# A change to a kernel

A Trainium2 kernel in raw Bass. Each change is traced through the code before it is run; then its result is given, and at the end why.

## The inputs

From the reference program:

~~~python
kernel_name = 'mk_cond_seq_d4_seqx_r4_11be6b'
~~~

The reference program's inputs, by name, type and shape:

~~~text
x: float32 [16, 256, 288]
cond_1152: float32 [16, 288]
L0_cond_P: float32 [288, 64]
L0_cond_W: float32 [2016, 288]
L0_cond_b: float32 [2016]
L1_cond_W_qkv: float32 [288, 864]
L1_cond_b_qkv: float32 [864]
L1_cond_W_proj: float32 [288, 288]
L1_cond_b_proj: float32 [288]
L1_cond_W_fc1: float32 [288, 1152]
L1_cond_b_fc1: float32 [1152]
L1_cond_W_fc2: float32 [1152, 288]
L1_cond_b_fc2: float32 [288]
L1_cond_W_ada: float32 [288, 1728]
L1_cond_b_ada: float32 [1728]
L2_cond_qkv_w: float32 [288, 864]
L2_cond_qkv_b: float32 [864]
L2_cond_out_w: float32 [288, 288]
L2_cond_out_b: float32 [288]
L2_cond_w1: float32 [288, 1152]
L2_cond_b1: float32 [1152]
L2_cond_w2: float32 [1152, 288]
L2_cond_b2: float32 [288]
L2_cond_ada_w: float32 [288, 1728]
L2_cond_ada_b: float32 [1728]
L3_cond_w_qkv: float32 [288, 864]
L3_cond_b_qkv: float32 [864]
L3_cond_w_proj: float32 [288, 288]
L3_cond_b_proj: float32 [288]
L3_cond_w_fc1: float32 [288, 1152]
L3_cond_b_fc1: float32 [1152]
L3_cond_w_fc2: float32 [1152, 288]
L3_cond_b_fc2: float32 [288]
L3_cond_w_ada: float32 [288, 1728]
L3_cond_b_ada: float32 [1728]
~~~

## The kernel

This version passes the check below. Parts that the changes do not touch are left out, as marked.

~~~python
from contextlib import ExitStack
import concourse.bass as bass
from concourse import mybir
F32 = mybir.dt.float32
F32R = mybir.dt.float32r
ALU = mybir.AluOpType
ACT = mybir.ActivationFunctionType
AX = mybir.AxisListType
P = 128
B, T, C = 16, 256, 288
R = 64
L = 3
H = 16
HD = C // H
KC, NCH = 96, 3
FF = 4 * C
# ... lines 17 to 21 left out
STACK_LOW = slice(R, KC + 1)
# ... lines 23 to 25 left out
NG = H // 4
NF = FF // P
# ... lines 28 to 30 left out
IN_COLS = V_START + C
# ... lines 32 to 34 left out
def rotation_setup(nc, dram, keep):
    mods, u_twice, g_rot = keep["mods"], keep["u_twice"], keep["g_rot"]
    ident = keep["ident"]
    with ExitStack() as ctx:
        def sb(name, shape, dt=F32):
            return ctx.enter_context(nc.sbuf_tensor(name, shape, dt))
        def sem(name):
            return ctx.enter_context(nc.semaphore(name))
        cond = sb("cond", [KC, NCH, B])
        silu_c = sb("silu_c", [KC + 1, NCH, B])
        w_ada = sb("w_ada", [KC + 1, L, NCH, ADA])
        gates = sb("gates", [B, L, 2 * C])
        w_rot = sb("w_rot", [KC + 1, NCH, R * R])
# ... lines 48 to 60 left out
        p_nat = sb("p_nat", [KC, NCH, R])
# ... lines 62 to 81 left out
        s_wada = [sem(f"s_wada{l}") for l in range(L)]
        s_bada = [sem(f"s_bada{l}") for l in range(L)]
# ... lines 84 to 137 left out
        def _(sp):
# ... lines 139 to 144 left out
            for n in range(4):
                part = slice(n * 1024, (n + 1) * 1024)
                sp.dma_start(w_rot[0:KC, :, part], dram["w_rot"][0:KC, :, part]).then_inc(s_wrot[n], 16)
            sp.dma_start(w_rot[KC:KC + 1, NCH - 1, :], dram["w_rot"][KC:KC + 1, NCH - 1, :]).then_inc(s_brot, 16)
            for l in range(L):
                sp.dma_start(w_ada[0:KC, l, :, :], dram["w_ada"][l, 0:KC]).then_inc(s_wada[l], 16)
                sp.dma_start(w_ada[KC:KC + 1, l, NCH - 1, :], dram["w_ada"][l, KC:KC + 1, NCH - 1, :])\
# ... lines 152 to 158 left out
            sp.wait_ge(s_gates, 2 * L)
# ... lines 160 to 162 left out
        def _(act):
# ... lines 164 to 189 left out
            for _ in elimination(act, step, skew=skew):
                pass
        @block.tensor
        def _(pe):
            mm = nc.tensor.matmul
            pe.wait_ge(s_p, 32)
            for c in range(NCH):
                last = mm(ps_a[0:R, 0, 0:R], p_nat[:, c, :], p_nat[:, c, :], start=c == 0, stop=c == NCH - 1)
# ... lines 198 to 216 left out
            def skew(n, parity):
                pe.wait_ge(s_rot_out, n + 1)
                for c in range(NCH):
                    k = KC + (c == NCH - 1)
                    last = mm(ps_b[0:B, parity, :], silu_c[0:k, c, :], w_rot[0:k, c, bass.ds(n * 512, 512)],
                              start=c == 0, stop=c == NCH - 1)
# ... lines 223 to 230 left out
            def modulation(l, outputs):
# ... lines 232 to 237 left out
                for n in outputs:
                    src, width = n // 3 * MOD_WIDTH + n % 3 * P, (P, P, KC)[n % 3]
                    for c in range(NCH):
                        k = KC + (c == NCH - 1)
                        mm(ada_ps[0:width, 0, n * B:(n + 1) * B], w_ada[0:k, l, c, src:src + width],
                           silu_c[0:k, c, :], start=c == 0, stop=c == NCH - 1)
            def gate_rows(l):
                for n in range(2):
                    src = GATE_START + n * C
                    for c in range(NCH):
                        k = KC + (c == NCH - 1)
                        last = mm(ada_ps[0:B, n, 192:192 + C], silu_c[0:k, c, :], w_ada[0:k, l, c, src:src + C],
                                  start=c == 0, stop=c == NCH - 1)
# ... lines 251 to 278 left out
            for c in range(NCH):
# ... lines 280 to 289 left out
        def _(dve):
# ... lines 291 to 318 left out
            def top_steps(j, parity):
# ... lines 320 to 328 left out
                V.tensor_scalar(c[5], c[3], norm, alpha, ALU.subtract, ALU.subtract).then_inc(s_top, 1)
                V.tensor_scalar(beta, c[3], norm, None, ALU.subtract).then_inc(s_top, 1)
# ... lines 331 to 350 left out
            for _ in gram_steps(0, 0):
                pass
            def square(r, n):
                dve.wait_ge(s_sq_ps, NPAIR * r + n + 1)
                for m, part in ((e_mat, slice(0, P)), (f_mat, slice(P, 2 * P))):
# ... lines 356 to 360 left out
            def modulation_out(l):
                dve.wait_ge(s_ada_ps, l + 1)
                out = ada_ps[:, 0, 0:12 * B].rearrange("p (k c b) -> p k c b", c=3, b=B)
                here = slice(l * B, (l + 1) * B)
                for rows, c in ((slice(0, P), slice(0, 2)), (slice(0, KC), slice(2, 3))):
                    for k in range(2):
                        V.tensor_copy(mods[rows, k, c, here], out[rows, k, c, :]).then_inc(s_ada_out, 1)
                    for k in range(2, 4):
                        V.tensor_scalar(mods[rows, k, c, here], out[rows, k, c, :], 1.0, None,
# ... lines 370 to 375 left out
            for half in range(2):
                h = slice(half * R, (half + 1) * R)
# ... lines 378 to 406 left out
            scaled_sum(f_mat, even[:, :, :], 0.5, blocks(ps_a), ALU.subtract).then_inc(s_sq, 2 * NPAIR)
# ... lines 408 to 424 left out
            u_ps = ps_a[0:KC, 0, 0:NCH * R].rearrange("p (c r) -> p c r", r=R)
# ... lines 426 to 431 left out
def apply_rotation(nc, dram, keep):
    ident, u_twice, g_rot = keep["ident"], keep["u_twice"], keep["g_rot"]
    with ExitStack() as ctx:
        def sb(name, shape, dt=F32):
            return ctx.enter_context(nc.sbuf_tensor(name, shape, dt))
        def sem(name):
            return ctx.enter_context(nc.semaphore(name))
        AHEAD = 4
        x_in = sb("r_x", [P, AHEAD, 2, C])
        x_t = sb("r_xt", [KC, 2, NCH, T])
# ... lines 442 to 465 left out
        def follows(m, k, n):
            return not isinstance(m, int) or AHEAD * m + k + n < B
        @block.sync
        def _(sp):
# ... lines 470 to 481 left out
        def _(act):
# ... lines 483 to 505 left out
        def _(pe):
            pe.sem_inc(s_d_ps, PRE_D)
            def transposes(m, k, ahead):
                slot, turn = (k + ahead) % AHEAD, (k + ahead) // AHEAD
                pe.wait_ge(s_x[slot], 16 * (m + turn) + 16)
                for c in range(NCH):
# ... lines 512 to 516 left out
            def into_subspace(i, k):
                pe.wait_ge(s_xt, 2 * i + 2)
                for c in range(NCH):
                    last = nc.tensor.matmul(z_ps[:, k % 2, 0:T], u_twice[:, c, :], x_t[:, k % 2, c, :],
                                            start=c == 0, stop=c == NCH - 1)
# ... lines 522 to 542 left out
        def _(dve):
# ... lines 544 to 559 left out
def layers(nc, dram, keep):
    dram["sum_scratch"] = nc.dram_tensor("sum_scratch", (4, 2 * 512), F32, kind="Internal").ap()
    ident, mods = keep["ident"], keep["mods"]
    with ExitStack() as ctx:
        def sb(name, shape, dt=F32):
            return ctx.enter_context(nc.sbuf_tensor(name, shape, dt))
        def sem(name):
            return ctx.enter_context(nc.semaphore(name))
        SLOTS = 3
        w_in = [sb(f"w_in{i}", [P, 3 - i, IN_COLS], F32R) for i in range(2)]
        w_out = [sb(f"w_out{i}", [P, NG, C], F32R) for i in range(2)]
        w_up = [sb(f"w_up{i}", [P, 3 - i, FF], F32R) for i in range(2)]
        w_down = [sb(f"w_down{i}", [P, NF, C], F32R) for i in range(2)]
        b_down = sb("b_down", [P, C], F32R)
        staging = sb("staging", [P, SLOTS, 3 * C])
# ... lines 575 to 593 left out
        k_stack = sb("k_stack", [P, H // 2, 2, T], F32R)
        v_sb = sb("v_sb", [P, 2, H, 32])
# ... lines 596 to 605 left out
        scores = [ctx.enter_context(nc.psum_tensor(f"scores{i}", [P, 2, 2, T], F32)) for i in range(2)]
        pv_ps = ctx.enter_context(nc.psum_tensor("pv_ps", [P, 512], F32))
        mlp2_ps = ctx.enter_context(nc.psum_tensor("mlp2_ps", [P, 512], F32))
        att_ps = ctx.enter_context(nc.psum_tensor("att_ps", [P, 512], F32))
        mlp_ps = ctx.enter_context(nc.psum_tensor("mlp_ps", [P, 512], F32))
        qk_bank = (att_ps, mlp_ps, att_ps)
        token_bank = (mlp_ps, mlp2_ps)
        up_bank = (mlp_ps, mlp2_ps)
        s_init = sem("s_init")
        s_kinit = sem("s_kinit")
        s_half = sem("s_half")
# ... lines 617 to 622 stand in the diff
        s_gate_f = sem("s_gate_f")
        s_stats = [sem("s_stats_a"), sem("s_stats_m")]
        s_var = [sem("s_var_a"), sem("s_var_m")]
        s_rstd = [sem("s_rstd_a"), sem("s_rstd_m")]
        s_pow = [sem("s_pow_a"), sem("s_pow_m")]
        s_xhat_a = sem("s_xhat_a")
        s_xhat_m = sem("s_xhat_m")
        s_tr_a = sem("s_tr_a")
        s_tr_m = sem("s_tr_m")
        s_h_a = sem("s_h_a")
        s_h_m = sem("s_h_m")
# ... lines 634 to 642 left out
        s_v_ps = sem("s_v_ps")
# ... lines 644 to 667 left out
        s_down = sem("s_down")
# ... lines 669 to 674 left out
        PRE_EXP, PRE_PV, G_PRE, PRE2, PRE = 2, 2, 2, 2, 1
# ... lines 676 to 678 left out
        def piece(name, high, low, low_rows, view, rows, cols):
            return dict(name=name, high=high, low=low, low_rows=low_rows, view=view, rows=rows, cols=cols)
        def chunks(name, pair, c, cols):
            if c < 2:
                return piece(name, pair[0][:, c, cols], pair[1][:, c, cols], slice(0, P), (slice(0, P), c, cols), P,
                             cols.stop - cols.start)
            stack = pair[0][0:STACK, 2, cols]
            return piece(name, stack, stack, STACK_LOW, (slice(0, STACK), 2, cols), STACK, cols.stop - cols.start)
        def groups(name, pair, n, size):
            g = slice(size * n, size * n + size)
            return piece(name, pair[0][:, g, :], pair[1][:, g, :], slice(0, P), (slice(0, P), g, slice(0, C)), P, size * C)
        pieces = [chunks("w_in", w_in, c, slice(0, IN_COLS)) for c in range(NCH)]
# ... lines 691 to 702 stand in the diff
            return part.rearrange("p (a c) -> p a c", c=C) if p["name"] in ("w_out", "w_down") else part
        def qkv_order(tile, rows_as_given):
            qk_part = tile[:, 0:2 * C if rows_as_given else V_START]
            if rows_as_given:
                pairs = qk_part.rearrange("p (b c) -> p b c", c=PAIR)
                return [pairs[:, 0:5, :], pairs[:, 8:13, :], pairs[:, 5:7, :], pairs[:, 13:16, :],
                        pairs[:, 7, :].rearrange("p (a c) -> p a c", c=HD), tile[:, 2 * C:3 * C]]
            tiles = qk_part.rearrange("p (m c) -> p m c", c=QK_ROWS)
            return [tiles[:, 0:5, 0:PAIR], tiles[:, 0:5, PAIR:2 * PAIR], tiles[:, 0:2, 2 * PAIR:3 * PAIR],
                    tiles[:, 2:5, 2 * PAIR:3 * PAIR], tiles[:, 0:2, 3 * PAIR:QK_ROWS], tile[:, V_START:IN_COLS]]
        def conversion(n, rows):
            p = pieces[n]
            if p["name"] != "w_in":
                return [(p["high"][rows], p["low"][rows], staged(n)[rows])]
            return list(zip(qkv_order(p["high"][rows], False), qkv_order(p["low"][rows], False),
                            qkv_order(staged(n)[rows], True)))
        def whole_run(engine, prologue, half_step, epilogue):
            prologue()
            half_step(0, 0)
            with engine.Fori(0, L - 1) as l:
# ... lines 723 to 728 left out
            half_step(L - 1, 1)
            with engine.Fori(2, B - 2) as b:
                half_step(L - 1, b)
            half_step(L - 1, B - 2)
            half_step(L - 1, B - 1)
            epilogue()
        def neighbours(l, b):
            start = isinstance(l, int) and isinstance(b, int) and l == 0 and b == 0
            final = isinstance(l, int) and isinstance(b, int) and l == L - 1
            return not start, not (final and b >= B - 1), not (final and b >= B - 2)
        def at(b, n):
            return isinstance(b, int) and b == n
        @block.sync
        def _(sp):
# ... lines 743 to 754 left out
            def into_stack(j, part, src, rows, units, signal):
                sp.dma_start(q_stack[PAIR * j:PAIR * j + PAIR, units, :].bitcast(F32),
                             qk[part][rows, src, :].bitcast(F32)).then_inc(signal, 16)
            def head_into_stack(j, par, part, src, row, units, signal, key=True):
                dest = slice(PAIR * j + HD * par, PAIR * j + HD * par + HD)
                stack = k_stack[dest, units, par, :] if key else q_stack[dest, units, :]
                sp.dma_start(stack.bitcast(F32), qk[part][row:row + HD, src, :].bitcast(F32)).then_inc(signal, 16)
            Q_PARTS, K_PARTS = (0, 1, 0), (0, 0, 1)
            def stacks(it, first=False):
# ... lines 764 to 766 left out
                for j in range(3):
                    into_stack(j, Q_PARTS[j], slice(0, 5), slice(0, PAIR), slice(0, 5), s_stack_a)
                for j in range(3):
                    for par in range(2):
                        head_into_stack(j, par, K_PARTS[j], slice(0, 5), PAIR + HD * par, slice(0, 5), s_stack_a)
                hold(s_st, 8 * it + PRE)
                for j in range(3):
                    into_stack(j, Q_PARTS[j], slice(0, 2), slice(2 * PAIR, 3 * PAIR), slice(5, 7), s_stack_b)
                    for par in range(2):
                        head_into_stack(j, par, Q_PARTS[j], slice(par, par + 1), 3 * PAIR, slice(7, 8), s_stack_b, key=False)
                for j in range(3):
                    for par in range(2):
                        head_into_stack(j, par, K_PARTS[j], slice(2, 5), 2 * PAIR + HD * par, slice(5, 8), s_stack_b)
# ... lines 780 to 788 left out
            def gate(it, tile, which, signal, free, count):
                hold(free, count)
                row = gate_rows[bass.ds(it, 1), which * C:(which + 1) * C]
                sp.dma_start(tile[:, :], row.rearrange("a c -> (a c)").partition_broadcast(P)).then_inc(signal, 16)
            def prologue():
                load_x_in(1, 1)
                sp.wait_ge(s_kinit, 5)
                stacks(0, first=True)
                negated_maxima(0)
            def half_step(l, b):
                it = l * B + b
                before, after, after_next = neighbours(l, b)
# ... lines 801 to 803 left out
                if after_next:
                    load_x_in(it + 2, (b + 2) % B if isinstance(b, int) else b + 2)
# ... lines 806 to 810 left out
                if before:
                    store(it - 1, (b - 1) % B if isinstance(b, int) else b - 1)
            def epilogue():
                store(L * B - 1, B - 1)
            whole_run(sp, prologue, half_step, epilogue)
            sp.wait_ge(s_x_st, 16 * B * (L + 1))
        @block.gpsimd
        def _(pool):
            tt = nc.gpsimd.tensor_tensor
# ... lines 820 to 825 left out
            def inverse_deviation(order, it):
# ... lines 827 to 830 left out
                tt(rstd[:, 1, :], rstd[:, 0, :], minus_half[:, :], ALU.pow).then_inc(s_rstd[order], 1)
            def low(out, full, high, signal):
                tt(out, full, high.bitcast(F32), ALU.subtract).then_inc(signal, 1)
            def stage(l, n):
                src = dram[pieces[n]["name"]][bass.ds(l, 1)]
                if pieces[n]["name"] == "b_down":
                    src = src.rearrange("l p c -> (l p) c")
                else:
                    src = src.rearrange("l p a c -> (l p) a c")[pieces[n]["view"]]
                pool.dma_start(staged(n), src).then_inc(s_stage[n % SLOTS], 16)
            def low_weights(name, l, which=None, last_layer=False):
# ... lines 842 to 855 stand in the diff
            def prologue():
# ... lines 857 to 863 stand in the diff
                attention_low(1)
            def half_step(l, b):
                it = l * B + b
                before, after, after_next = neighbours(l, b)
                if before:
                    add_attention(it - 1)
                    inverse_deviation(1, it - 1)
# ... lines 871 to 888 stand in the diff
                for half in range(2):
                    pool.wait_ge(s_o_norm, 2 * it + half + 1)
                    low(o_att[1][:, half, :], o_full[:, half, :], o_att[0][:, half, :], s_o_lo)
# ... lines 892 to 898 stand in the diff
                pool.wait_ge(s_xmid, 16 * it + 16)
                for t in range(2):
                    pool.wait_ge(s_proj_gated, 2 * it + t + 1 + PRE)
                    tt(x_one[:, t, :], x_mid[:, t, :], gated[:, t, :], ALU.add).then_inc(s_x_one, 1)
            def mlp_low(it):
                pool.wait_ge(s_hhi_m, 3 * it + 2)
                low(h_mlp[1][:, :, :], h_full[:, 0:2, :], h_mlp[0][:, 0:2, :], s_hlo_m)
            def hidden_low(it, n):
                tiles = slice(2 * n, min(2 * n + 2, NF))
                width = (tiles.stop - tiles.start) * T
                pool.wait_ge(s_gelu, 2 * (UP_USES * it + n + 1))
                low(hidden[1][:, tiles, :].rearrange("p a t -> p (a t)"), g_full[:, n % 2, 0:width],
                    hidden[0][:, tiles, :].rearrange("p a t -> p (a t)"), s_g_lo)
            def add_mlp(it):
                for t in range(2):
# ... lines 914 to 916 left out
                    tt(x_out[:, t, :], x_one[:, t, :], gated[:, t, :], ALU.add).then_inc(s_x_out, 1)
            def epilogue():
                it = L * B - 1
# ... lines 920 to 927 left out
        def _(act):
# ... lines 929 to 934 left out
            def high_weights(name, l, which=None):
                for n in OF[name] if which is None else [OF[name][k] for k in which]:
                    act.wait_ge(s_stage[n % SLOTS], 16 * (l * (NP // SLOTS) + n // SLOTS + 1))
                    for high, _, full in conversion(n, slice(0, pieces[n]["rows"])):
                        last = evict(high, full, ACT.Copy)
                    last.then_inc(s_w_high, 1)
            def attention_modulate(it, chunks, a_before, m_before):
                if 0 in chunks:
# ... lines 943 to 948 left out
                for c in chunks:
                    act.wait_ge(s_tr_a, TRS * it + c // 2 + 1)
                    rows = P if c < 2 else KC
                    bank = att_ps if c < 2 else pv_ps
                    evict(h_full[0:rows, c, :], bank[0:rows, (c % 2) * T:(c % 2 + 1) * T], ACT.Identity,
                          scale=mods[0:rows, 2, c, bass.ds(it, 1)], bias=mods[0:rows, 0, c, bass.ds(it, 1)])\
                        .then_inc(s_h_a, 1)
            def qk_high(it, n):
# ... lines 957 to 960 left out
                tiles = slice(2 * n, min(2 * n + 2, QK_TILES))
                rows = qk_rows_of(2 * n)
                width = (tiles.stop - tiles.start) * T
                evict(qk[0][0:rows, tiles, :].rearrange("p a t -> p (a t)"), qk_bank[n][0:rows, 0:width], ACT.Copy)\
                    .then_inc(s_qk_hi, 1)
            def v_evict(it, kt):
                act.wait_ge(s_v_ps, 2 * it + kt + 1 + PRE)
                if kt == 0:
                    act.wait_ge(s_pv, NG * it + PRE_PV)
                evict(v_sb[:, kt, :, 0:HD], att_ps[:, 0:C].rearrange("p (h d) -> p h d", d=HD), ACT.Copy)\
# ... lines 971 to 1001 left out
                    act.dma_start(inv_sum[32 * i:32 * i + 32, :, :].rearrange("d h t -> d (h t)"),
                                  dram["inv_scratch"][i].partition_broadcast(32)).then_inc(s_inv_ld, 16)
            def gelu(it, n):
                act.wait_ge(s_up, UP_USES * it + n + 1 + PRE)
                act.wait_ge(s_g_lo, UP_USES * it + max(n - 1, 0) + G_PRE)
                if n == 0:
                    act.wait_ge(s_down, 2 * it + PRE)
                tiles = slice(2 * n, min(2 * n + 2, NF))
                width = (tiles.stop - tiles.start) * T
                bank = up_bank[n % 2]
                evict(g_full[:, n % 2, 0:width], bank[:, 0:width], ACT.Gelu_apprx_tanh).then_inc(s_gelu, 1)
# ... lines 1013 to 1019 stand in the diff
                act.wait_ge(s_init, 5)
                act.wait_ge(s_kinit, 5)
                for kt in range(2):
                    v_evict(0, kt)
                attention_modulate(1, (0, 1, 2), 1, None)
                high_weights("w_out", 0)
            def half_step(l, b):
                it = l * B + b
                before, after, after_next = neighbours(l, b)
                negate_maxima(it)
                for n in range(3):
                    if after:
                        qk_high(it + 1, n)
                    if n < 2:
                        if at(b, 1):
                            high_weights("w_up", l, (n + 1,))
                        exponentials(it, n)
                for u in range(2, 5):
                    exponentials(it, u)
                    if at(b, 0) and before and u == 3:
                        act.wait_ge(s_proj, 2 * it + PRE)
                        high_weights("w_out", l)
                    if at(b, 1):
                        high_weights("w_up", l, (u + 1,))
# ... lines 1044 to 1052 stand in the diff
                if after:
                    v_evict(it + 1, 0)
                if before:
                    load_table(ACT.Gelu_apprx_tanh)
                    gelu(it - 1, 0)
                load_sums(it)
                if after:
# ... lines 1060 to 1067 stand in the diff
                        if n == 3:
                            spread_inverse(it, (0, 1))
                    spread_inverse(it, (2, 3))
                    load_table(ACT.Exp)
                else:
                    store_inverse(it)
# ... lines 1074 to 1081 stand in the diff
                it = L * B - 1
                for n in range(UP_USES):
                    gelu(it, n)
            whole_run(act, prologue, half_step, epilogue)
        @block.tensor
        def _(pe):
            mm = nc.tensor.matmul
            pe.sem_inc(s_st, PRE)
            pe.sem_inc(s_down, PRE)
            pe.sem_inc(s_pv, PRE_PV)
            for sm in (s_v_ps, s_up, s_max_ps, s_proj):
                pe.sem_inc(sm, PRE)
            pe.sem_inc(s_tr_m, PRE)
            pe.wait_ge(s_init, 4)
            def split(out, high, low_part, weights, steps, start=True, stop=True):
                n, total = 0, 3 * len(steps)
                for s in steps:
                    a, c = s
                    for left, w in ((high, 0), (high, 1), (low_part, 0)):
# ... lines 1101 to 1108 left out
            def transposes(it, bank, chunks, done):
                for c in chunks:
# ... lines 1111 to 1115 left out
            def attention_transposes(it, v_before=True):
                pe.wait_ge(s_xhat_a, 4 * it + 4)
                if v_before:
                    pe.wait_ge(s_v, 2 * it + PRE)
                    pe.wait_ge(s_o_full, 2 * it - 2 + PRE)
                transposes(it, att_ps, (0, 1), s_tr_a)
                transposes(it, pv_ps, (2,), s_tr_a)
# ... lines 1123 to 1130 left out
            def qk_tiles(it, n, m_between=True):
                if n == 0:
# ... lines 1133 to 1135 left out
                    pe.wait_ge(s_h_a, NCH * it + NCH)
                elif n == 1:
                    if m_between:
                        pe.wait_ge(s_proj_gated, 2 * it - 3 + PRE)
                    elif it > 0:
# ... lines 1141 to 1143 left out
                for m in range(2 * n, min(2 * n + 2, QK_TILES)):
                    cols = slice(m * QK_ROWS, m * QK_ROWS + qk_rows_of(m))
                    for count, (w, h) in enumerate(channel_steps(w_in, h_att)):
# ... lines 1147 to 1149 left out
            def values(it, kt):
# ... lines 1151 to 1154 left out
                for count, (w, h) in enumerate(channel_steps(w_in, h_att)):
                    last = mm(att_ps[:, 0:C], h[:, kt * P:(kt + 1) * P], w[:, V_START:IN_COLS],
                              start=count == 0, stop=count == 6)
                last.then_inc(s_v_ps, 1)
            def score_unit(it, u):
# ... lines 1160 to 1167 left out
                r = slice(0, PAIR_ROWS)
                for par in range(2):
                    for qt in range(2):
                        last = mm(scores[u % 2][:, par, qt, :], q_stack[r, u, qt * P:(qt + 1) * P],
                                  k_stack[r, u, par, :], start=True, stop=True)
                last.then_inc(s_score, 1)
            def maxima_transposes(it, after):
                pe.wait_ge(s_max, 8 * it + 8)
                pe.wait_ge(s_h_a, NCH * (it + 2 if after else it + 1))
# ... lines 1177 to 1181 left out
            def shifted_unit(it, u):
# ... lines 1183 to 1186 left out
                r = slice(0, SHIFTED_ROWS)
                for par in range(2):
                    for kt in range(2):
                        last = mm(scores[u % 2][:, par, kt, :], k_stack[r, u, par, kt * P:(kt + 1) * P],
                                  q_stack[r, u, :], start=True, stop=True)
                last.then_inc(s_st, 1)
            def weighted_values(it, g):
# ... lines 1194 to 1197 left out
                for kt in range(2):
                    for i in range(4):
                        u = 2 * g + i // 2
                        last = mm(pv_ps[32 * i:32 * i + 32, (g % 2) * T:(g % 2 + 1) * T], v_sb[:, kt, 4 * g + i, :],
                                  probs[:, u % 4, i % 2, kt, :], start=kt == 0, stop=kt == 1, tile_position=(0, 32 * i))
                last.then_inc(s_pv, 1)
            def projection(it, t):
# ... lines 1205 to 1207 left out
                split(token_bank[t][:, 0:C], o_att[0], o_att[1], w_out,
                      [(lambda o, g=g: o[:, g // 2, (g % 2) * T + t * P:(g % 2) * T + (t + 1) * P],
                        lambda w, g=g: w[:, g, :]) for g in range(NG)]).then_inc(s_proj, 1)
            def up(it, n):
                if n == 0:
                    pe.wait_ge(s_hlo_m, it + 1 + PRE)
                    pe.wait_ge(s_hhi_m, 3 * it + 3)
                    pe.wait_ge(s_h_m, NCH * it + NCH)
                elif n == 1:
# ... lines 1217 to 1219 left out
                for m in range(2 * n, min(2 * n + 2, NF)):
                    for count, (w, h) in enumerate(channel_steps(w_up, h_mlp)):
                        last = mm(up_bank[n % 2][:, (m % 2) * T:(m % 2 + 1) * T], w[:, m * P:(m + 1) * P], h,
                                  start=count == 0, stop=count == 6)
                last.then_inc(s_up, 1)
            def down(it, t, part):
                if part == 0:
                    if t == 0:
                        pe.wait_ge(s_gelu, 2 * (UP_USES * it + UP_USES))
                    mm(token_bank[t][:, 0:C], ones[:, :], b_down[:, :], start=True, stop=False)
                tiles = range(3 * part, 3 * part + 3)
                pe.wait_ge(s_g_lo, UP_USES * it + tiles[-1] // 2 + 1 + G_PRE)
                last = split(token_bank[t][:, 0:C], hidden[0], hidden[1], w_down,
                             [(lambda h, m=m: h[:, m, t * P:(t + 1) * P], lambda w, m=m: w[:, m, :]) for m in tiles],
                             start=False, stop=part == 2)
# ... lines 1235 to 1244 stand in the diff
                values(0, 1)
                attention_transposes(1)
                for u in range(8):
                    score_unit(0, u)
            def half_step(l, b):
                it = l * B + b
                before, after, after_next = neighbours(l, b)
                if before:
                    if at(b, 1):
                        weights_ready("w_out", l)
                    projection(it - 1, 0)
                maxima_transposes(it, after)
                if before:
                    projection(it - 1, 1)
                if after and at(b, B - 1):
                    weights_ready("w_in", l + 1)
                for n in range(3):
                    if after:
                        qk_tiles(it + 1, n, m_between=before)
# ... lines 1264 to 1266 left out
                if before:
                    mlp_transposes(it - 1, after)
                shifted_unit(it, 4)
                shifted_unit(it, 5)
                weighted_values(it, 1)
                shifted_unit(it, 6)
                if after:
                    values(it + 1, 0)
                shifted_unit(it, 7)
                weighted_values(it, 2)
                weighted_values(it, 3)
# ... lines 1278 to 1302 stand in the diff
                projection(it, 1)
                mlp_transposes(it, False)
                for n in range(UP_USES):
                    up(it, n)
                for t in range(2):
                    for part in range(3):
                        down(it, t, part)
            whole_run(pe, prologue, half_step, epilogue)
        @block.vector
        def _(dve):
            tt = nc.vector.tensor_tensor
            nc.vector.memset(ones[:, :].bitcast(F32), 1.0).then_inc(s_init, 1)
            nc.vector.memset(h_att[0][:, 2, :].bitcast(F32), 1.0).then_inc(s_init, 1)
            nc.vector.memset(h_mlp[0][:, 2, :].bitcast(F32), 1.0).then_inc(s_init, 1)
            nc.vector.memset(b_down[:, :].bitcast(F32), 0.0).then_inc(s_init, 1)
# ... lines 1318 to 1328 left out
            def x_hats(order, it, x_tile, done):
                dve.wait_ge(s_var[order], 2 * it + 2)
                dve.wait_ge(s_rstd[order], it + 1)
                for t in range(2):
                    for out, part in ((x_hat[:, t, 0:C], x_tile[:, t, :]),
                                      (x_hat[:, t, C:MOD_WIDTH].rearrange("p (n c) -> p n c", n=2),
                                       x_tile[:, t, 2 * P:C].unsqueeze(1).to_broadcast([P, 2, C - 2 * P]))):
                        nc.vector.tensor_scalar(out, part, mean_var[:, t, 0:1], rstd[:, 1, t:t + 1],
                                                ALU.subtract, ALU.mult).then_inc(done, 1)
# ... lines 1338 to 1342 left out
            def high(h, it, done):
                low_rows = slice(C - 2 * P, 2 * (C - 2 * P))
# ... lines 1345 to 1347 left out
                tt(h[low_rows, 2, :], h_full[low_rows, 2, :], h[low_rows, 2, :].bitcast(F32), ALU.subtract)\
                    .then_inc(done, 1)
            def attention_high(it):
                dve.wait_ge(s_h_a, NCH * it + NCH)
                dve.wait_ge(s_v_ps, 2 * it + PRE)
                high(h_att[0], it, s_hhi_a)
            def qk_low(it, n):
                dve.wait_ge(s_qk_hi, QK_USES * it + n + 1)
                tiles = slice(2 * n, min(2 * n + 2, QK_TILES))
                rows = qk_rows_of(2 * n)
                width = (tiles.stop - tiles.start) * T
# ... lines 1359 to 1364 stand in the diff
                    dve.wait_ge(s_max_ps, it + PRE)
                nc.vector.tensor_reduce(out=maxima[:, :, :, u].rearrange("p q r -> p r q"), in_=scores[u % 2][:, :, :, :],
                                        axis=AX.X, op=ALU.max).then_inc(s_max, 1)
            def inverse(it):
                dve.wait_ge(s_sum, 16 * it + 16)
                nc.vector.reciprocal(inv_few[:, :], sums[:, :]).then_inc(s_inv, 1)
            def normalise(it):
                dve.wait_ge(s_inv_ld, 64 * it + 64)
                dve.wait_ge(s_proj, 2 * it + PRE)
                for half in range(2):
                    tt(o_att[0][:, half, :], o_full[:, half, :], inv_sum[:, half, :], ALU.mult).then_inc(s_o, 1)
            def gate_projection(it):
                dve.wait_ge(s_gate_a, 16 * it + 16)
                for t in range(2):
                    dve.wait_ge(s_proj, 2 * it + t + 1 + PRE)
                    dve.wait_ge(s_x_out, 2 * it - 1 + t + PRE2)
                    tt(gated[:, t, :], token_bank[t][:, 0:C], gate_a[:, :], ALU.mult).then_inc(s_proj_gated, 1)
            def mlp_norm(it):
                norm(1, it, x_one, lambda t: dve.wait_ge(s_x_one, 2 * it + t + 1 + PRE), s_xhat_m)
            def mlp_modulate(it, h_before):
                dve.wait_ge(s_hlo_a, h_before)
                for c in range(NCH):
                    dve.wait_ge(s_tr_m, TRS * it + c // 2 + 1 + PRE)
                    rows = P if c < 2 else KC
                    dve.sem_inc(s_tick[2], 1)
                    bank = mlp_ps if c < 2 else mlp2_ps
                    nc.vector.tensor_scalar(h_full[0:rows, c, :], bank[0:rows, (c % 2) * T:(c % 2 + 1) * T],
                                            mods[0:rows, 3, c, bass.ds(it, 1)], mods[0:rows, 1, c, bass.ds(it, 1)],
                                            ALU.mult, ALU.add).then_inc(s_h_m, 1)
            def mlp_high(it):
                dve.wait_ge(s_h_m, NCH * it + NCH)
                dve.wait_ge(s_up, UP_USES * it + PRE)
                high(h_mlp[0], it, s_hhi_m)
            def gate_down(it, t):
                if t == 0:
                    dve.wait_ge(s_gate_f, 16 * it + 16)
                dve.wait_ge(s_down, 2 * it + t + 1 + PRE)
                tt(gated[:, t, :], token_bank[t][:, 0:C], gate_f[:, :], ALU.mult).then_inc(s_down_gated, 1)
# ... lines 1403 to 1410 stand in the diff
                ones_rows = v_sb[last_rows].rearrange("p k h d -> p (k h d)").rearrange("p (u t) -> p u t", t=T)
                for par in range(2):
                    for u in (0, 4):
# ... lines 1414 to 1420 stand in the diff
                dve.wait_ge(s_tr_a, TRS)
                x_hats(0, 1, x_in, s_xhat_a)
                attention_high(1)
                for u in range(8):
                    unit_max(0, u)
            def half_step(l, b):
                it = l * B + b
                before, after, after_next = neighbours(l, b)
                if before:
                    gate_projection(it - 1)
                    mlp_norm(it - 1)
                if after:
                    qk_low(it + 1, 0)
                if before:
                    dve.wait_ge(s_tr_a, TRS * (it + 2 if after else it + 1))
                    x_hats(1, it - 1, x_one, s_xhat_m)
                if after:
                    qk_low(it + 1, 1)
                    qk_low(it + 1, 2)
                if before:
                    mlp_modulate(it - 1, it + 2 if after else it + 1)
                    mlp_high(it - 1)
                if after_next:
                    attention_norm(it + 2)
                if after_next:
# ... lines 1446 to 1452 stand in the diff
                    if u == 6 and after_next:
                        attention_high(it + 2)
                    if u == 6 and before:
                        gate_down(it - 1, 0)
                    if after:
                        unit_max(it + 1, u)
                if before:
                    gate_down(it - 1, 1)
            def epilogue():
                it = L * B - 1
                gate_projection(it)
# ... lines 1464 to 1471 left out
def _in_chunks(np, weight, bias):
    n = weight.shape[1]
    out = np.zeros((KC + 1, NCH, n), weight.dtype)
    out[0:KC] = weight.reshape(NCH, KC, n).transpose(1, 0, 2)
    out[KC, NCH - 1] = bias
# ... lines 1477 to 1496 left out
_LAYERS = [
    dict(qkv=("L1_cond_W_qkv", "L1_cond_b_qkv"), out=("L1_cond_W_proj", "L1_cond_b_proj"),
         up=("L1_cond_W_fc1", "L1_cond_b_fc1"), down=("L1_cond_W_fc2", "L1_cond_b_fc2"),
         ada=("L1_cond_W_ada", "L1_cond_b_ada")),
    dict(qkv=("L2_cond_qkv_w", "L2_cond_qkv_b"), out=("L2_cond_out_w", "L2_cond_out_b"),
         up=("L2_cond_w1", "L2_cond_b1"), down=("L2_cond_w2", "L2_cond_b2"),
         ada=("L2_cond_ada_w", "L2_cond_ada_b")),
    dict(qkv=("L3_cond_w_qkv", "L3_cond_b_qkv"), out=("L3_cond_w_proj", "L3_cond_b_proj"),
         up=("L3_cond_w_fc1", "L3_cond_b_fc1"), down=("L3_cond_w_fc2", "L3_cond_b_fc2"),
         ada=("L3_cond_w_ada", "L3_cond_b_ada")),
]
def _layout(np, inputs):
# ... lines 1509 to 1511 left out
    index = np.zeros((R, R), np.int64)
    index[upper] = np.arange(len(upper[0]))
    index = index + index.T
    signs = (np.triu(np.ones((R, R)), 1) - np.tril(np.ones((R, R)), -1)) * 2.0 ** -SQUARINGS
    b_down = np.zeros((L, R // 2 + 1, C), f)
    for n, w in enumerate(_LAYERS):
        b_down[n, [0, R // 2]] = a[w["down"][1]]
    pick = lambda key, lay: np.stack([lay(np, a[w[key][0]], a[w[key][1]]) for w in _LAYERS])
    return {
        "x": a["x"].reshape(B, 2, P, C).transpose(0, 2, 1, 3),
        "cond_t": a["cond_1152"].T.reshape(NCH, KC, B).transpose(1, 0, 2),
        "p_t": a["L0_cond_P"].T,
        "p_nat": a["L0_cond_P"].reshape(NCH, KC, R).transpose(1, 0, 2),
        "w_rot": _in_chunks(np, a["L0_cond_W"].T[:, index.reshape(-1)], a["L0_cond_b"][index.reshape(-1)]),
        "w_ada": pick("ada", _modulation),
        "w_in": pick("qkv", _stacked),
        "w_out": pick("out", _by_head),
        "w_up": pick("up", _stacked),
        "w_down": np.stack([a[w["down"][0]].reshape(NF, P, C).transpose(1, 0, 2) for w in _LAYERS]),
# ... lines 1531 to 1535 left out
def build(nc, dram):
    dram["v_scratch"] = nc.dram_tensor("v_scratch", (B, R * R), F32, kind="Internal").ap()
    dram["gate_scratch"] = nc.dram_tensor("gate_scratch", (L, B, 2 * C), F32, kind="Internal").ap()
    dram["qk_scratch"] = nc.dram_tensor("qk_scratch", (2, 2, H // 2, 2, HD, T), F32, kind="Internal").ap()
    dram["inv_scratch"] = nc.dram_tensor("inv_scratch", (4, 2 * 512), F32, kind="Internal").ap()
    with ExitStack() as ctx:
        def sb(name, shape):
            return ctx.enter_context(nc.sbuf_tensor(name, shape, F32))
        keep = {"ident": sb("ident", [P, P]), "mods": sb("mods", [P, 4, 3, L * B])}
        with ExitStack() as inner:
            for name, shape in (("u_twice", [KC, NCH, P]), ("g_rot", [P, NPAIR, C])):
# ... lines 1547 to 1565 left out
~~~

## The check

Each version is built for the chip and then run in the instruction-level simulator with its race detector on. The run must end, and the outputs must be finite and agree with the reference within bounds. A version can fail by a data race, a semaphore race, a deadlock, NaN or inf, wrong values, a read of memory that it has not written, or a refusal by the build. The simulator fills memory that was never written with NaN and refuses most reads of bytes that still belong to an earlier tile.

## Change 1, to the kernel above

~~~diff
--- before.py
+++ after.py
@@ -617,6 +617,8 @@
         s_stage = [sem(f"s_stage{n}") for n in range(SLOTS)]
         s_w_high = sem("s_w_high")
         s_w_low = sem("s_w_low")
+        s_v_high = sem("s_v_high")
+        s_v_low = sem("s_v_low")
         s_xin = sem("s_xin")
         s_xmid = sem("s_xmid")
         s_gate_a = sem("s_gate_a")
@@ -691,12 +693,17 @@
         for p in pieces:
             p["cols"], p["view"] = 3 * C, (p["view"][0], p["view"][1], slice(0, 3 * C))
         pieces += [groups("w_out", w_out, n, 2) for n in range(2)]
-        pieces += [chunks("w_up", w_up, c, slice(n * 576, n * 576 + 576)) for c in range(NCH) for n in range(2)]
+        pieces += [chunks("w_up", w_up, c, slice(n * 576, n * 576 + 576)) for n in range(2) for c in range(NCH)]
         pieces += [groups("w_down", w_down, n, 3) for n in range(3)]
         bias_rows = b_down[0:R // 2 + 1, :]
         pieces += [piece("b_down", bias_rows, bias_rows, slice(R // 2, R // 2 + 1), None, R // 2 + 1, C)]
         NP = len(pieces)
         OF = {name: range(a, b) for name, a, b in (("w_in", 0, 3), ("w_out", 3, 5), ("w_up", 5, 11), ("w_down", 11, 15))}
+        BY_VECTOR = [*OF["w_in"], *OF["w_down"]]
+        BY_OTHERS = [*OF["w_out"], *OF["w_up"]]
+        def converted(n, l):
+            made = BY_VECTOR if n in BY_VECTOR else BY_OTHERS
+            return len(made) * l + made.index(n) + 1
         def staged(n):
             p = pieces[n]
             part = staging[0:p["rows"], n % SLOTS, 0:p["cols"]]
@@ -842,14 +849,21 @@
                 for n in OF[name] if which is None else [OF[name][k] for k in which]:
                     p = pieces[n]
                     rows = p["low_rows"]
-                    pool.wait_ge(s_w_high, NP * l + n + 1)
+                    pool.wait_ge(s_w_high, converted(n, l))
                     for high, low_part, full in conversion(n, rows):
                         last = tt(low_part, full, high.bitcast(F32), ALU.subtract)
                     last.then_inc(s_w_low, 1)
                     follower = (l, n + SLOTS) if n + SLOTS < NP else (l + 1, n % SLOTS)
-                    pool.wait_ge(s_w_low, NP * l + n + 1)
+                    pool.wait_ge(s_w_low, converted(n, l))
                     if n + SLOTS < NP or not last_layer:
                         stage(*follower)
+            def stage_behind(l, which, last_layer=False):
+                for n in which:
+                    pool.wait_ge(s_v_low, converted(n, l))
+                    if n + SLOTS < NP:
+                        stage(l, n + SLOTS)
+                    elif not last_layer:
+                        stage(l + 1, n % SLOTS)
             def attention_low(it):
                 pool.wait_ge(s_hhi_a, 3 * it + 2)
                 low(h_att[1][:, :, :], h_full[:, 0:2, :], h_att[0][:, 0:2, :], s_hlo_a)
@@ -857,7 +871,9 @@
                 for n in range(SLOTS):
                     stage(0, n)
                 inverse_deviation(0, 0)
-                low_weights("w_in", 0)
+                nc.gpsimd.memset(v_sb[:, :, :, :], 1.0).then_inc(s_init, 1)
+                nc.gpsimd.memset(k_stack[:, :, :, :].bitcast(F32), 0.0).then_inc(s_kinit, 1)
+                stage_behind(0, OF["w_in"])
                 attention_low(0)
                 inverse_deviation(0, 1)
                 low_weights("w_out", 0)
@@ -871,18 +887,19 @@
                 if at(b, 0) and before:
                     low_weights("w_out", l)
                 if at(b, 1):
-                    low_weights("w_up", l)
+                    low_weights("w_up", l, (0, 1, 2))
                 if before:
                     mlp_low(it - 1)
                 if after_next:
                     inverse_deviation(0, it + 2)
                 if at(b, 1):
-                    low_weights("w_down", l, (0,))
+                    low_weights("w_up", l, (3, 4, 5))
+                    stage_behind(l, OF["w_down"][0:1])
                 if before:
                     for n in range(UP_USES):
-                        if at(b, 1) and n in (1, 2):
-                            low_weights("w_down", l, (1,) if n == 1 else (2, 3), last_layer=isinstance(l, int) and l == L - 1)
                         hidden_low(it - 1, n)
+                if at(b, 1):
+                    stage_behind(l, OF["w_down"][1:4], last_layer=isinstance(l, int) and l == L - 1)
                 for half in range(2):
                     pool.wait_ge(s_o, 2 * it + half + 1)
                     tt(o_full[:, half, :], o_full[:, half, :], inv_sum[:, half, :], ALU.mult).then_inc(s_o_norm, 1)
@@ -892,7 +909,7 @@
                 if after_next:
                     attention_low(it + 2)
                 if at(b, B - 2) and after_next:
-                    low_weights("w_in", l + 1)
+                    stage_behind(l + 1, OF["w_in"])
                 if before:
                     add_mlp(it - 1)
             def add_attention(it):
@@ -1013,7 +1030,6 @@
                 evict(hidden[0][:, tiles, :].rearrange("p a t -> p (a t)"), bank[:, 0:width], ACT.Gelu_apprx_tanh)\
                     .then_inc(s_gelu, 1)
             def prologue():
-                high_weights("w_in", 0)
                 attention_modulate(0, (0, 1, 2), None, None)
                 for n in range(QK_USES):
                     qk_high(0, n)
@@ -1044,9 +1060,6 @@
                 exponentials(it, 5)
                 copy_o(it, 0)
                 exponentials(it, 6)
-                if at(b, 1):
-                    act.wait_ge(s_down, 2 * it - 2 + PRE)
-                    high_weights("w_down", l, (0,))
                 exponentials(it, 7)
                 copy_o(it, 1)
                 gather_sums(it)
@@ -1060,8 +1073,6 @@
                     v_evict(it + 1, 1)
                 if before:
                     for n in range(1, UP_USES):
-                        if at(b, 1) and n in (1, 2):
-                            high_weights("w_down", l, (1,) if n == 1 else (2, 3))
                         gelu(it - 1, n)
                         if n == 2:
                             store_inverse(it)
@@ -1074,8 +1085,6 @@
                     spread_inverse(it, range(4))
                 if after_next:
                     attention_modulate(it + 2, (0, 1, 2), None if before else it + 2, it if before else None)
-                if at(b, B - 2) and after_next:
-                    high_weights("w_in", l + 1)
                 if at(b, 0):
                     high_weights("w_up", l, (0,))
             def epilogue():
@@ -1235,10 +1244,11 @@
                 if part == 2:
                     last.then_inc(s_down, 1)
             def weights_ready(name, l):
-                pe.wait_ge(s_w_low, NP * l + OF[name].stop)
+                n = OF[name].stop - 1
+                pe.wait_ge(s_v_low if n in BY_VECTOR else s_w_low, converted(n, l))
             def prologue():
+                attention_transposes(0, v_before=False)
                 weights_ready("w_in", 0)
-                attention_transposes(0, v_before=False)
                 for n in range(QK_USES):
                     qk_tiles(0, n, m_between=False)
                 values(0, 0)
@@ -1278,25 +1288,27 @@
                 m = it - 1
                 if before:
                     if at(b, 1):
-                        weights_ready("w_up", l)
+                        pe.wait_ge(s_w_low, converted(OF["w_up"][2], l))
                     up(m, 0)
                 if after:
                     values(it + 1, 1)
                 if before:
                     for n in range(1, UP_USES):
+                        if at(b, 1) and n == 2:
+                            weights_ready("w_up", l)
                         up(m, n)
-                    if at(b, 1):
-                        weights_ready("w_down", l)
                 if after:
                     score_unit(it + 1, 0)
                     score_unit(it + 1, 1)
                 if after_next:
                     attention_transposes(it + 2)
+                if at(b, 1):
+                    weights_ready("w_down", l)
                 for n in range(6):
+                    if before:
+                        down(m, n // 3, n % 3)
                     if after:
                         score_unit(it + 1, n + 2)
-                    if before:
-                        down(m, n // 3, n % 3)
             def epilogue():
                 it = L * B - 1
                 projection(it, 0)
@@ -1359,6 +1371,17 @@
                 tt(qk[1][0:rows, tiles, :].rearrange("p a t -> p (a t)"), qk_bank[n][0:rows, 0:width],
                    qk[0][0:rows, tiles, :].rearrange("p a t -> p (a t)").bitcast(F32), ALU.subtract)\
                     .then_inc(s_qk_lo, 1)
+            def convert_weights(l, which):
+                for n in which:
+                    dve.wait_ge(s_stage[n % SLOTS], 16 * (l * (NP // SLOTS) + n // SLOTS + 1))
+                    for high, _, full in conversion(n, slice(0, pieces[n]["rows"])):
+                        last = nc.vector.tensor_copy(high, full)
+                    last.then_inc(s_v_high, 1)
+                for n in which:
+                    dve.wait_ge(s_v_high, converted(n, l))
+                    for high, low_part, full in conversion(n, pieces[n]["low_rows"]):
+                        last = tt(low_part, full, high.bitcast(F32), ALU.subtract)
+                    last.then_inc(s_v_low, 1)
             def unit_max(it, u):
                 dve.wait_ge(s_score, 8 * it + u + 1)
                 if u == 0:
@@ -1403,8 +1426,8 @@
             def prologue():
                 attention_norm(0)
                 x_hats(0, 0, x_in, s_xhat_a)
-                nc.vector.memset(v_sb[:, :, :, :], 1.0).then_inc(s_init, 1)
-                nc.vector.memset(k_stack[:, :, :, :].bitcast(F32), 0.0).then_inc(s_kinit, 1)
+                convert_weights(0, OF["w_in"])
+                attention_high(0)
                 dve.wait_ge(s_init, 5)
                 dve.wait_ge(s_kinit, 1)
                 last_rows = slice(P - 32, P)
@@ -1414,7 +1437,6 @@
                         nc.vector.tensor_scalar(k_stack[last_rows, u:u + 4, par, :], ones_rows,
                                                 ident[last_rows, PAIR_ROWS + par:PAIR_ROWS + par + 1], None,
                                                 ALU.mult).then_inc(s_kinit, 1)
-                attention_high(0)
                 for n in range(QK_USES):
                     qk_low(0, n)
                 attention_norm(1)
@@ -1446,7 +1468,14 @@
                     dve.wait_ge(s_tr_a, TRS * (it + 2))
                     dve.wait_ge(s_tr_m, TRS * it + PRE)
                     x_hats(0, it + 2, x_in, s_xhat_a)
+                if at(b, 1):
+                    convert_weights(l, OF["w_down"][0:3])
                 inverse(it)
+                if at(b, 1):
+                    convert_weights(l, OF["w_down"][3:4])
+                if at(b, B - 2) and after_next:
+                    dve.wait_ge(s_v_ps, 2 * it + 4 + PRE)
+                    convert_weights(l + 1, OF["w_in"])
                 for u in range(8):
                     if u == 3:
                         normalise(it)
~~~

### Trace

1. The diff in order.
 - Two semaphores are added, `s_v_high` and `s_v_low`.
 - The `w_up` pieces 5..10 are reordered to first column half c0,c1,c2, then second half c0,c1,c2. `BY_VECTOR`, `BY_OTHERS` and `converted` are added.
 - Pool: `low_weights` counts by `converted`, and `stage_behind` is new. The prologue gains the `v_sb` and `k_stack` memsets, and `half_step` is reordered.
 - ACT: all `w_in` and `w_down` conversions go, with one `s_down` wait.
 - PE: the `weights_ready` semaphores change, the waits move, and `down` precedes `score_unit`.
 - DVE: `convert_weights` is new. The memsets are removed, `attention_high(0)` is moved, and conversions are added at b=1 and b=B-2, the latter behind an `s_v_ps` wait.

2. Counts. `BY_VECTOR` = 0,1,2,11,12,13,14, so 7 per layer. `BY_OTHERS` = 3..10, so 8 per layer.
 - DVE increments in the order w_in(l), w_down(l), w_in(l+1): 7l+1..3, 7l+4..7, then 7(l+1)+1. `converted` gives the same numbers.
 - ACT makes 3,4 (w_out), 5 at the end of b=0, 6,7 at n=0,1, then 8,9,10 at u=2,3,4: 8l+1..8l+8. Pool follows in that order. The counts agree.

3. Staging slots, n%3. Pieces 0,1,2 are staged in the prologue.
 - `stage_behind` on w_in issues 3,4,5. `low_weights` on 3,4 issues 6,7; on 5,6,7 it issues 8,9,10; on 8,9,10 it issues 11,12,13.
 - `stage_behind` on 11 issues 14; on 12,13,14 it issues the next layer's 0,1,2, since 12%3=0, 13%3=1, 14%3=2.
 - Each piece is issued once and five pass per slot per layer, matching `16 * (l * (NP // SLOTS) + n // SLOTS + 1)`.
 - Pool waits `s_v_low` (in `low_weights`, `s_w_low`) before refilling. That increment follows both the copy and the subtraction that read the slot. The last layer skips the refill after 12..14. Closed.

4. Can `pe.wait_ge(s_init, 4)` now be met by the wrong increments? Four printed DVE memsets increment it, and the fifth increment moves to Pool.
 - Pool's memset stands after `inverse_deviation(0, 0)`, which computes the deviation from DVE's variance. DVE emits those statistics after its four memsets.
 - Pool's wait is in lines left out, but `s_var` is the signal `x_hats` uses for that result, and the data dependence requires such a wait. DVE is strict FIFO by the Trainium skill's TensorE page. So 4 means the same four memsets.
 - `s_kinit`: Pool gives 1, DVE waits for 1, then adds four. SP and ACT still wait for 5.

5. Who writes `v_sb` and `k_stack` before the first read? DVE reads `ones_rows` after `dve.wait_ge(s_init, 5)` and writes `k_stack` after `s_kinit` 1. ACT's `v_evict` follows both 5s. Pool memsets in SBUF are legal for GPSIMD, which is barred only from PSUM.

6. `attention_high(0)` now precedes DVE's `s_init` wait. Does its write to `h_att[0]` stand unordered behind the memset? It waits `s_h_a` 3, from ACT, which waits `s_tr_a`, from PE, which waited `s_init` 4. The chain orders it.

7. Prologue for a cycle.
 - Pool stages 0..2 and makes rstd. DVE then does `x_hats(0)`, the w_in highs and lows.
 - Pool's `stage_behind` passes, then `attention_low(0)` waits on DVE's `attention_high(0)`. That needs ACT's modulate, which needs PE's transposes, now ahead of `weights_ready`.
 - `qk_tiles(0)` needs `s_v_low` 3 and both halves of h. `qk_low(0)` follows, then `attention_norm(1)`, for which Pool waits in `inverse_deviation(0, 1)`. Pool reaches `low_weights("w_out", 0)`, ACT's last prologue item, with its stages issued. No cycle.

8. Operands of `convert_weights`. `tensor_copy` reads F32 staging into F32R tiles, and `tt` takes the full and high parts on the same rows, so both SBUF inputs start in one quadrant.
 - Rows are 0:128, 0:STACK, 0:33, 64:97 and 32:33. The 64:97 and 32:33 cases subtract in place, element for element.
 - The lows wait `s_v_high` for their own piece; a semaphore is one of the cures the Vector page names for a stale same-engine read after write. Only the last instruction of a piece signals, but DVE runs in queue order and does not start the next op until the pipe empties.

9. Overwrite of weights still in use.
 - `w_down` and `b_down` at (l,1): the last reader is `down(it-2)`. DVE's `gate_down(it-2, 1)` ended the previous half step on `s_down` 2(it-2)+2+PRE, so the reads are done. For l=0 there is none.
 - `w_in` at B-2: the readers are `qk_tiles(it+1)` and `values(it+1)`. The wait 2*it+4+PRE equals `values(it+1, 1)`, and PE matmuls complete in order.
 - `w_up`: ACT writes piece 5 after the gelus of it-1, which waited for all five `s_up` of the old layer.

10. `w_up` halves. `up(m,0)` reads columns 0:256 and `up(m,1)` 256:512, both below 576. `up(m,2)` reads 512:768, across the border. PE waits for piece 7 before n=0 and for piece 10 before n=2. Pieces 8..10 write columns 576 and up, disjoint from the first reads.

11. Deadlock at b=1.
 - Pool makes lows 5,6,7, then `mlp_low`, then `inverse_deviation(0, it+2)`, which needs DVE's `attention_norm`. That needs PE's `mlp_transposes(it-1)`, which precede `shifted_unit(it,4)`. ACT meanwhile waits at piece 8 only for a stage already issued.
 - Pool makes lows 8..10, staging 11..13. DVE converts those three, having passed `x_hats` with `s_rstd` given. Pool stages 14 before `hidden_low`.
 - DVE's `inverse(it)` needs ACT's `load_sums`, behind `gelu(it-1,0)`, behind `up(m,0)`, which needs piece 7 only. DVE then converts 14, already staged.
 - Pool's later `stage_behind` comes after all `hidden_low` calls, so gelu is not starved.

12. PE's new order at the tail. `down(m,0,0)` before `score_unit(it+1,2)` waits for all gelus.
 - ACT between gelus needs `s_inv`, which DVE gives before `unit_max`, and Pool's `hidden_low`. Neither needs score units 2..7.
 - `weights_ready("w_down")` needs DVE's conversion, also before `unit_max`. `gate_down(it-1,0)` at u=6 needs n=2, already passed. `down` writes `mlp_ps`/`mlp2_ps` after every gelu read, so no bank is shared in time.

13. Deadlock at B-2. DVE waits for `values(it+1,1)` before `unit_max`. PE reaches it after `up(m,0)`, whose inputs DVE and Pool made earlier. ACT's `v_evict(it+1,0)` stands after `gather_sums`, with no need of `unit_max`. The exact waits inside `values` are left out; nothing printed points to later DVE work. `stage_behind(l+1, ...)` on Pool follows `attention_low(it+2)`, which DVE serves at u=6.

14. The removed ACT wait `s_down` 2*it-2+PRE is repeated by `gelu(it-1,0)`: `2 * it + PRE` at it-1 is the same number. No ordering is lost.

15. Weighing: no fault was found. The riskiest new access is DVE's overwrite of `w_in` at B-2, closed by `dve.wait_ge(s_v_ps, 2 * it + 4 + PRE)`. The next is the shared `s_init`, closed by Pool's dependence on DVE's statistics. The left-out waits in `values` and `inverse_deviation` leave a small doubt. The version is forecast to pass.

Verdict before the run: it passes the check (chance of passing: 86 in 100).

### Result

The version passed the check.

## Why change 1 passed

A near version failed with a semaphore race:

~~~text
SemaphoreRace: DVE (I-10691) increments semaphore 163:s_w_high from 11 to 12 and is not ordered after Pool (I-3389)'s wait for it >= 10, which can be met by Activation (I-4437) (incremented it to 10) and also by this update: on hardware the wait may pass after either.
~~~

From that version to this one (the hunks that bear on the fault; 5 others are left out):

~~~diff
--- before.py
+++ after.py
@@ -618,4 +618,6 @@
         s_w_high = sem("s_w_high")
         s_w_low = sem("s_w_low")
+        s_v_high = sem("s_v_high")
+        s_v_low = sem("s_v_low")
         s_xin = sem("s_xin")
         s_xmid = sem("s_xmid")
@@ -698,4 +700,9 @@
         NP = len(pieces)
         OF = {name: range(a, b) for name, a, b in (("w_in", 0, 3), ("w_out", 3, 5), ("w_up", 5, 11), ("w_down", 11, 15))}
+        BY_VECTOR = [*OF["w_in"], *OF["w_down"]]
+        BY_OTHERS = [*OF["w_out"], *OF["w_up"]]
+        def converted(n, l):
+            made = BY_VECTOR if n in BY_VECTOR else BY_OTHERS
+            return len(made) * l + made.index(n) + 1
         def staged(n):
             p = pieces[n]
@@ -843,15 +850,15 @@
                     p = pieces[n]
                     rows = p["low_rows"]
-                    pool.wait_ge(s_w_high, NP * l + n + 1)
+                    pool.wait_ge(s_w_high, converted(n, l))
                     for high, low_part, full in conversion(n, rows):
                         last = tt(low_part, full, high.bitcast(F32), ALU.subtract)
                     last.then_inc(s_w_low, 1)
                     follower = (l, n + SLOTS) if n + SLOTS < NP else (l + 1, n % SLOTS)
-                    pool.wait_ge(s_w_low, NP * l + n + 1)
+                    pool.wait_ge(s_w_low, converted(n, l))
                     if n + SLOTS < NP or not last_layer:
                         stage(*follower)
-            def stage_behind(name, l, last_layer=False):
-                for n in OF[name]:
-                    pool.wait_ge(s_w_low, NP * l + n + 1)
+            def stage_behind(l, which, last_layer=False):
+                for n in which:
+                    pool.wait_ge(s_v_low, converted(n, l))
                     if n + SLOTS < NP:
                         stage(l, n + SLOTS)
@@ -888,9 +895,10 @@
                 if at(b, 1):
                     low_weights("w_up", l, (3, 4, 5))
+                    stage_behind(l, OF["w_down"][0:1])
                 if before:
                     for n in range(UP_USES):
                         hidden_low(it - 1, n)
                 if at(b, 1):
-                    stage_behind("w_down", l, last_layer=isinstance(l, int) and l == L - 1)
+                    stage_behind(l, OF["w_down"][1:4], last_layer=isinstance(l, int) and l == L - 1)
                 for half in range(2):
                     pool.wait_ge(s_o, 2 * it + half + 1)
@@ -1363,15 +1372,15 @@
                    qk[0][0:rows, tiles, :].rearrange("p a t -> p (a t)").bitcast(F32), ALU.subtract)\
                     .then_inc(s_qk_lo, 1)
-            def convert_weights(name, l):
-                for n in OF[name]:
+            def convert_weights(l, which):
+                for n in which:
                     dve.wait_ge(s_stage[n % SLOTS], 16 * (l * (NP // SLOTS) + n // SLOTS + 1))
                     for high, _, full in conversion(n, slice(0, pieces[n]["rows"])):
                         last = nc.vector.tensor_copy(high, full)
-                    last.then_inc(s_w_high, 1)
-                for n in OF[name]:
-                    dve.wait_ge(s_w_high, NP * l + n + 1)
+                    last.then_inc(s_v_high, 1)
+                for n in which:
+                    dve.wait_ge(s_v_high, converted(n, l))
                     for high, low_part, full in conversion(n, pieces[n]["low_rows"]):
                         last = tt(low_part, full, high.bitcast(F32), ALU.subtract)
-                    last.then_inc(s_w_low, 1)
+                    last.then_inc(s_v_low, 1)
             def unit_max(it, u):
                 dve.wait_ge(s_score, 8 * it + u + 1)
@@ -1461,9 +1470,11 @@
                     x_hats(0, it + 2, x_in, s_xhat_a)
                 if at(b, 1):
-                    convert_weights("w_down", l)
+                    convert_weights(l, OF["w_down"][0:3])
                 inverse(it)
+                if at(b, 1):
+                    convert_weights(l, OF["w_down"][3:4])
                 if at(b, B - 2) and after_next:
                     dve.wait_ge(s_v_ps, 2 * it + 4 + PRE)
-                    convert_weights("w_in", l + 1)
+                    convert_weights(l + 1, OF["w_in"])
                 for u in range(8):
                     if u == 3:
~~~

The change makes Vector a second producer of converted weights, beside Activation for the high parts and Pool for the low parts. The easiest break is in the counters.

In the near version both engines counted on one semaphore: Activation raised `s_w_high` for `w_out` and `w_up`, and Vector raised it for `w_in` and `w_down`. Pool's wait for 10 is piece 9 of layer 0, made by Activation. Vector's step from 11 to 12 is piece 11. Pool issues piece 11's DMA right after the low part of piece 8, before it waits for 10, so nothing makes Vector's increment follow that wait, or Activation's step to 10. The message states the rule: a wait must not be one that different, unordered increments can meet.

Here `s_v_high` and `s_v_low` belong to Vector alone, leaving `s_w_high` to Activation and `s_w_low` to Pool. `converted` counts 7 and 8 pieces per layer, in each producer's own order.

A second risk is three slots for four `w_down` pieces. Piece 14 reuses piece 11's slot and is staged only after 11's low part. The near version made all four highs before any low, which by the code would block; the message shown reports the race, not this. Here `OF["w_down"][0:3]` comes first, `stage_behind(l, OF["w_down"][0:1])` refills the slot, and `[3:4]` follows.

On a chip. No chip run of this version is shown, and a pass in the simulator leaves that open.

The trace in hindsight. The forecast was right. Steps 2, 3 and 11 decided it: separate counts of 7 and 8, five passes per slot, and piece 14 staged before Vector converts it. The trace did not say that one shared counter would race.

Step 8 is false where it says Vector "does not start the next op until the pipe empties": the Vector page says a next op that is not held starts earlier, and that the DRAIN is not a data-visibility fence. In-order queueing and the semaphore wait carry that step.

Step 4 rested on the left-out wait in `inverse_deviation`, step 12 on the left-out `s_inv` wait, and step 13 on the left-out waits in `values`. The pass settles these for the simulator.

To carry over. When part of a conversion chain moves to a second engine, check that no wait on a counting semaphore can be met by different, unordered increments. Check also that a batch needing more pieces than staging slots releases a slot before waiting for the next piece.
